# A change to a kernel

A Trainium2 kernel in raw Bass. Each change is traced through the code before it is run; then its result is given, and at the end why.

## The inputs

From the reference program:

~~~python
kernel_name = 'mk_conv_preact_d4_conv_nchw256_r4_1f32fe'
~~~

The reference program's inputs, by name, type and shape:

~~~text
x: float32 [16, 64, 16, 16]
L0_conv_pre_w: float32 [64, 64]
L0_conv_pre_b: float32 [64]
L0_conv_pre_gn_g: float32 [64]
L0_conv_pre_gn_b: float32 [64]
L0_conv_sp_w1: float32 [64, 16]
L0_conv_sp_b1: float32 [16]
L0_conv_sp_w2: float32 [16, 16]
L0_conv_sp_b2: float32 [16]
L0_conv_alpha_w: float32 [16, 24]
L0_conv_alpha_b: float32 [24]
L0_conv_mu_w: float32 [16, 24]
L0_conv_mu_b: float32 [24]
L0_conv_sigma_w: float32 [16, 24]
L0_conv_sigma_b: float32 [24]
L0_conv_mix_w: float32 [16, 24]
L0_conv_mix_b: float32 [24]
L0_conv_gate_w: float32 [16, 4]
L0_conv_gate_b: float32 [4]
L0_conv_post_w: float32 [64, 64]
L0_conv_post_b: float32 [64]
L0_conv_post_gn_g: float32 [64]
L0_conv_post_gn_b: float32 [64]
L1_conv_W_in: float32 [296, 64]
L1_conv_conv_w: float32 [160, 1, 3, 3]
L1_conv_conv_b: float32 [160]
L1_conv_dt_bias: float32 [8]
L1_conv_A_log: float32 [8]
L1_conv_D: float32 [8]
L1_conv_ln_g: float32 [128]
L1_conv_ln_b: float32 [128]
L1_conv_W_out: float32 [64, 128]
L2_conv_Wq: float32 [64, 64]
L2_conv_bq: float32 [64]
L2_conv_Wk: float32 [64, 64]
L2_conv_bk: float32 [64]
L2_conv_Wv: float32 [64, 64]
L2_conv_bv: float32 [64]
L2_conv_Wo: float32 [64, 64]
L2_conv_bo: float32 [64]
L3_conv_weight: float32 [64, 64, 3, 3]
L3_conv_bias: float32 [64]
L3_conv_off_w: float32 [18, 64, 3, 3]
L3_conv_off_b: float32 [18]
L3_conv_mask_w: float32 [9, 64, 3, 3]
L3_conv_mask_b: float32 [9]
~~~

## The kernel

This version passes the check below. Parts that the changes do not touch are left out, as marked.

~~~python
from contextlib import ExitStack
import numpy as np
import concourse.bass as bass
from concourse import mybir
F32 = mybir.dt.float32
BF16 = mybir.dt.bfloat16
ALU = mybir.AluOpType
ACT = mybir.ActivationFunctionType
AX = mybir.AxisListType
B, C, H, W = 16, 64, 16, 16
N = H * W
P = 128
NP = B // 2
EPS = 1e-5
G0, NB, S0 = 4, 6, 16
NPAR = 4 * NB + 1
POOLED = 2
DI, NH1, HD1, DS1 = 128, 8, 16, 16
HP, WP = H + 2, W + 2
W3 = 3
NH2, HD2 = 8, 8
NQ = B // 4
WEIGHED = (0, 2, 3, 5, 6, 7)
ONES_PAIR = 1.0019378662109375
def ds(start, size):
    return bass.ds(start, size)
def from_turn(n, first):
    return not isinstance(n, int) or n >= first
class Memory:
    semaphores = None
    def __init__(self, nc, name):
        self.nc, self.name, self.ctx = nc, name, ExitStack()
    def __enter__(self):
        self.ctx.__enter__()
        return self
    def __exit__(self, *a):
        return self.ctx.__exit__(*a)
    def sb(self, name, shape, dt=F32):
        return self.ctx.enter_context(self.nc.sbuf_tensor(f"{self.name}_{name}", shape, dt))
    def ps(self, name, shape, dt=F32):
        return self.ctx.enter_context(self.nc.psum_tensor(f"{self.name}_{name}", shape, dt))
    def sem(self, name):
        return Memory.semaphores.enter_context(self.nc.semaphore(f"{self.name}_{name}"))
    def sems(self, names):
        return [self.sem(n) for n in names.split()]
class Steps:
    def __init__(self, eng, sem, n=0):
        self.eng, self.sem, self.n = eng, sem, n
    def __call__(self, ins):
        ins.then_inc(self.sem, 1)
        self.n += 1
        self.eng.wait_ge(self.sem, self.n)
    def free(self, ins):
        ins.then_inc(self.sem, 1)
        self.n += 1
    def settle(self):
        self.eng.wait_ge(self.sem, self.n)
class NormSignals:
    def __init__(self, mem):
        self.own, self.stats_ready, self.mean_ready, self.sp_ready, self.spread_ready, self.var_ready, self.sd_ready = (
            mem.sems("norm_own norm_stats norm_mean norm_sp norm_spread norm_var norm_sd"))
        self.norms = self.own_steps = 0
        self.x_bn, self.x_stats = mem.sb("x_bn", [P, NP, 6]), mem.sem("x_stats")
class GroupNorm:
    def __init__(self, mem, signals, name, avg, mean, spread, of_x=0):
        self.signals = signals
        signals.norms += 1
        self.turn = signals.norms
        self.avg, self.mean, self.spread = avg, mean, spread
        self.of_x = of_x
        self.bn, self.mv = signals.x_bn if of_x else mem.sb(name + "_bn", [P, NP, 6]), mem.sb(name + "_mv", [P, NP, 2])
        self.d, self.sp, self.var, self.sd, self.scale, self.shift = (
            mem.sb(f"{name}_{n}", [P, NP]) for n in ("d", "sp", "var", "sd", "scale", "shift"))
# ... lines 74 to 106 left out
    def tensor(self, pe):
        on, turn = self.signals, self.turn
        pe.wait_ge(on.stats_ready, turn)
        pe.matmul(self.mean, self.avg[:], self.mv[:, :, 0], start=True, stop=True).then_inc(on.mean_ready, 1)
        pe.wait_ge(on.sp_ready, turn)
        pe.matmul(self.spread, self.avg[:], self.var[:], start=True, stop=True).then_inc(on.spread_ready, 1)
    def scalar(self, act):
        on, turn = self.signals, self.turn
        act.wait_ge(on.var_ready, turn)
        act.activation(self.sd[:], self.sp[:], ACT.Sqrt).then_inc(on.sd_ready, 1)
class Weights:
    def __init__(self, m, ins):
        shapes = [
            dict(w_pre=[P, P], avg8=[P, P], l0_vec=[P, 6], w_s1=[P, 32], b_s1=[32, 1], w_s2=[32, P], b_s2=[P, 1],
                 same_group=[P, P], w_par=[P, NPAR], b_par=[P, NPAR], w_post=[P, P]),
            dict(w_in=[P, DI + 32], w_z=[P, DI], w_dt=[P, 32], w_out=[P, C], w_out2=[P, P], ident=[P, P], center=[P, P],
                 ones=[P, C], quarter=[P, 4], l1_vec=[P, 7]),
            dict(w_q=[P, P], w_k=[P, P], w_v=[P, P], w_o=[P, 2, C], b_v=[P, P], l2_vec=[P, 3]),
            dict(w_off=[P, 6, 32], w_all=[P, 2 * W3 * W3 * C], sel=[P, 3, P], grid=[P, N], w_grid=[P, 32], l3_vec=[P, 3])]
        self.loaded = m.sems("loaded0 loaded1 loaded2 loaded3")
        self.tile = {name: m.sb(name, shape) for layer in shapes for name, shape in layer.items()}
        self.loads = [[(self.tile[name][:], ins[name]) for name in layer] for layer in shapes]
        cw = self.tile["conv_w"] = m.sb("conv_w", [P, 6, DI + 32])
        self.loads[1] += [(cw[C * e:C * e + C, 3 * k:3 * k + 3, :], ins["conv_w"][2 * k + e:2 * k + e + 1].broadcast_to([C, 3, DI + 32]))
                          for k, e in ((0, 0), (0, 1), (1, 0))]
    def load(self, sp, layers):
        for layer in layers:
            for dst, src in self.loads[layer]:
                sp.dma_start(dst, src).then_inc(self.loaded[layer], 16)
    def wait(self, eng, layer):
        eng.wait_ge(self.loaded[layer], 16 * len(self.loads[layer]))
    def named(self, names):
        return [self.tile[n] for n in names.split()]
def layer0(nc, ins, signals, weights, x, avg2, stacks):
    with Memory(nc, "L0") as m:
        w_pre, w_post, avg8, same_group, w_s1, w_s2, w_par, b_par, b_s1, b_s2, vec = weights.named(
            "w_pre w_post avg8 same_group w_s1 w_s2 w_par b_par b_s1 b_s2 l0_vec")
        xn, z = m.sb("xn", [P, NP, N]), m.sb("z", [P, NP, N])
# ... lines 145 to 161 left out
        (uu_ready, pooled_ready, e_ready, poly_ready, t_ready, t_used, norm2_ready, out_ready, added, odd_added) = m.sems(
            "uu_ready pooled_ready e_ready poly_ready t_ready t_used norm2_ready out_ready added odd_added")
        with nc.Block() as block:
            @block.gpsimd
            def _(pool):
                stacks.fill_q(pool, 0)
                stacks.fill_k(pool, 0)
                stacks.fill_q(pool, 1)
                pool.wait_ge(xn_ready, NP)
                stacks.fill_k(pool, 1)
                stacks.fill_q(pool, 2)
# ... lines 173 to 189 left out
                for p in range(1, NP, 2):
                    pool.wait_ge(out_ready, p + 1)
                    pool.tensor_tensor(x[:, p, :], x[:, p, :], xn[:, p, :], ALU.add).then_inc(odd_added, 1)
            @block.sync
            def _(sp):
                sp.dma_start(avg2[:], ins["avg2"]).then_inc(avg_in, 16)
                for h in range(2):
                    half = slice(4 * h, 4 * h + 4)
                    sp.dma_start(x[:, half], ins["x"].rearrange("(n e) c h w -> (e c) n (h w)", e=2)[:, half]).then_inc(x_in[h], 16)
                weights.load(sp, range(4))
            @block.vector
            def _(dve):
# ... lines 202 to 206 left out
                for p in range(NP):
                    dve.tensor_scalar(xn[:, p, :], x[:, p, :], gn_x.scale[:, p:p + 1], gn_x.shift[:, p:p + 1],
                                      ALU.mult, ALU.add).then_inc(xn_ready, 1)
                def y1_pair(p):
                    if p % 2 == 0:
                        dve.wait_ge(y1_ready, p // 2 + 1)
                    return y1[:, p, :]
# ... lines 214 to 259 left out
                def y2_pair(p):
                    dve.wait_ge(t_used, (p | 1) + 3)
                    return y2[:, p, :]
                gn_2.vector(dve, y2_pair, vec[:, 3:4], vec[:, 4:5], vec[:, 5:6])
                dve.sem_inc(norm2_ready, 1)
                for p in range(NP):
                    if p % 2 == 0:
                        dve.wait_ge(out_ready, p + 1)
                        dve.tensor_tensor(x[:, p, :], x[:, p, :], xn[:, p, :], ALU.add).then_inc(added, 1)
                        dve.wait_ge(added, p // 2 + 1)
                    else:
                        dve.wait_ge(odd_added, p // 2 + 1)
                    dve.bn_stats(signals.x_bn[:, p, :], x[:, p, :]).then_inc(signals.x_stats, 1)
            @block.tensor
            def _(pe):
# ... lines 275 to 277 left out
                for h in range(NP // 2):
                    pe.wait_ge(xn_ready, 2 * h + 2)
                    pe.matmul(y1[:, 2 * h:2 * h + 2, :], w_pre[:], xn[:, 2 * h:2 * h + 2, :], start=True, stop=True).then_inc(y1_ready, 1)
                gn_1.tensor(pe)
                pe.wait_ge(z_ready, NP)
# ... lines 283 to 299 left out
            def _(act):
# ... lines 301 to 317 left out
                with act.Fori(0, NP // 4) as i:
                    for turn in range(4):
                        k, q = 4 * i + turn, turn % 2
                        act.wait_ge(t_ready, k + 1)
                        for j in range(NB - POOLED):
                            act.activation(uu[:, q, j, :], z[:, ds(k, 1), :], ACT.Square, scale=inv[:, ds(k, 1), j],
                                           bias=minus_mu[:, ds(k, 1), j]).then_inc(uu_ready, 1)
                        act.wait_ge(uu_ready, (NB - POOLED) * (k + 1))
                        act.wait_ge(pooled_ready, 3 * k + 3)
# ... lines 327 to 332 left out
def pad_stack(pool, edge_ready, xpad, stack):
    pool.memset(xpad[:], 0.0).then_inc(edge_ready, 1)
    pool.wait_ge(edge_ready, 1)
    pool.memset(stack[C:P, :, H * WP + WP:HP * WP], 0.0).then_inc(edge_ready, 1)
def send_stack(sp, xpad_ready, stack_in, xpad, stack):
    for g in range(NQ):
        sp.wait_ge(xpad_ready, 2 * g + 2)
        src = xpad[:, 2 * g:2 * g + 2, :]
        dst = stack[:, 4 * g:4 * g + 4, :].rearrange("p (n e) s -> p n e s", e=2)
        for e in range(2):
            sp.dma_start(dst[0:C, :, e, :], src[C * e:C * e + C]).then_inc(stack_in[g], 16)
            sp.dma_start(dst[C:P, :, e, 0:(HP - 1) * WP], src[C * e:C * e + C, :, WP:HP * WP]).then_inc(stack_in[g], 16)
def image(stack, b, n=1):
    return stack[:, ds(b, n), :].rearrange("p n (r c) -> p n r c", c=WP)
def tap(stack, b, g, n=1):
    r, c = (0, g) if g < 3 else (2, g - 3)
    return image(stack, b, n)[:, :, r:r + H, c:c + W]
class Stacks:
    def __init__(self, m):
        self.k_st, self.q_st = m.sb("k_st", [P, NQ, 4, 2, 2, N], BF16), m.sb("q_st", [P, 2, NQ, 4, 2, 2, N], BF16)
        self.filled = m.sem("filled")
    def fill_q(self, pool, g):
        for h in range(2):
            pool.memset(self.q_st[:, h, g].rearrange("p a b c n -> p (a b c n)").bitcast(F32), 0.0).then_inc(self.filled, 1)
    def fill_k(self, pool, g):
        pool.memset(self.k_st[:, g].rearrange("p a b c n -> p (a b c n)").bitcast(F32), ONES_PAIR).then_inc(self.filled, 1)
def layer1(nc, ins, signals, weights, x, avg2):
    with Memory(nc, "L1") as m:
# ... lines 361 to 380 left out
        added, scaled, sd_ready = m.sems("added scaled sd_ready")
        with nc.Block() as block:
            @block.sync
            def _(sp):
                sp.wait_ge(edge_ready, 3)
                send_stack(sp, xpad_ready, stack_in, xpad, stack)
            @block.gpsimd
            def _(pool):
                pad_stack(pool, edge_ready, xpad, stack)
                pool.wait_ge(edge_ready, 2)
                pool.memset(cw[C:P, 3:6, :], 0.0).then_inc(edge_ready, 1)
                pool.wait_ge(edge_ready, 3)
                pool.memset(b_t[:], 0.0).then_inc(edge_ready, 1)
            @block.vector
            def _(dve):
# ... lines 396 to 423 left out
                def over_deviation(q):
                    dve.wait_ge(sd_ready, q + 1)
                    dve.reciprocal(sd[:], sd[:]).then_inc(scaled, 1)
                    dve.wait_ge(scaled, 2 * q + 1)
                    dve.tensor_tensor(sd[:], o[:], sd[:], ALU.mult).then_inc(scaled, 1)
                    dve.wait_ge(scaled, 2 * q + 2)
                def add(q):
                    x_quad = x[:, ds(2 * q, 2), :]
                    dve.scalar_tensor_tensor(out=x_quad, in0=sd[:], scalar=b_out[:], in1=x_quad, op0=ALU.add, op1=ALU.add).then_inc(added, 1)
                    dve.wait_ge(added, q + 1)
                    for h in range(2):
                        dve.bn_stats(signals.x_bn[:, ds(2 * q + h, 1), :].rearrange("p i s -> p (i s)"),
                                     x[:, ds(2 * q + h, 1), :].rearrange("p i s -> p (i s)")).then_inc(signals.x_stats, 1)
                def quad(q, first=False, last=False):
                    dve.tensor_copy(b_t[:, :, :, DS1:2 * DS1].rearrange("p h j k -> p (h j) k"),
                                    bt_all[:, ds(q, 1)].rearrange("p q h j k -> p (q h j) k")).then_inc(bt_copied, 1)
                    dve.wait_ge(xt_ready, q + 1)
                    for h in range(2):
# ... lines 442 to 474 left out
            def _(act):
# ... lines 476 to 485 left out
                def deviation(q):
                    act.wait_ge(o_copied, 2 * q + 4)
                    act.activation(sd[:], var[:], ACT.Sqrt).then_inc(sd_ready, 1)
                def quad(q, first):
                    act.wait_ge(conv_ready, 2 * q + 1)
                    act.wait_ge(y_ready, 2 * q + 2)
                    act.activation(xs[:], xs_ps[:], ACT.Silu, bias=vec[:, 0:1]).then_inc(acts_ready, 1)
                    act.wait_ge(conv_ready, 2 * q + 2)
                    act.activation(zs[:], z_ps[:], ACT.Silu).then_inc(acts_ready, 1)
                    if not first:
                        deviation(q - 1)
                    act.wait_ge(cen_y, q + 1)
                    act.activation(sq[:], t_y, ACT.Square).then_inc(sq_ready, 1)
                quad(0, True)
                with act.Fori(1, NQ) as q:
                    quad(q, False)
                act.wait_ge(added, NQ - 1)
                deviation(NQ - 1)
            @block.tensor
            def _(pe):
# ... lines 506 to 510 left out
                def conv_xs(q, start, stop):
                    for k in range(start, stop):
                        h, g = divmod(k, 6)
                        mm = pe.matmul(xs_ps[:, 2 * h:2 * h + 2, :], w_tap[:, g, 0:DI], tap(stack, 4 * q + 2 * h, g, 2),
                                       start=(g == 0), stop=(g == 5))
                    if stop == 12:
                        mm.then_inc(conv_ready, 1)
                def conv_bc(q):
                    for g in range(6):
                        for j in range(4):
                            mm = pe.matmul(z_ps[32 * j:32 * j + 32, q, :], w_tap[:, g, DI:DI + 32], tap(stack, 4 * q + j, g),
                                           start=(g == 0), stop=(g == 5))
                    return mm
                def proj_z(q):
                    for h in range(2):
                        mm = pe.matmul(z_ps[:, 2 * h:2 * h + 2, :], w_z[:], image(stack, 4 * q + 2 * h, 2)[:, :, 1:1 + H, 1:1 + W],
                                       start=True, stop=True)
                    mm.then_inc(conv_ready, 1)
                def quad(q, more):
                    pe.wait_ge(o_copied, 2 * q + 2)
                    pe.wait_ge(acts_ready, 2 * q + 1)
# ... lines 532 to 593 left out
def layer2(nc, ins, signals, weights, x, avg2, stacks):
    SLOTS = 8
    TOP = 6
    LOADS = 12 + 6
    with Memory(nc, "L2") as m:
        w_q, w_k, w_v, ident, w_o, b_v, vec = weights.named("w_q w_k w_v ident w_o b_v l2_vec")
        xn = m.sb("xn", [P, NP, N])
# ... lines 601 to 610 left out
        scratch = [nc.dram_tensor(f"L2_{n}_parts", (NQ, 3, 2, HD2, 4, 2, 2 * N), BF16, kind="Internal").ap() for n in "qk"]
# ... lines 612 to 619 left out
        with nc.Block() as block:
# ... lines 621 to 623 left out
                def store_parts(g):
                    for s in range(2):
                        sp.wait_ge(parts_ready, 2 * g + s + 1)
                        for b in range(2):
                            dst = scratch[s][g].rearrange("t e d p b n -> b (e d p) t n")[b]
                            sp.dma_start(dst, parts[C * b:C * b + C, g, s]).then_inc(stored[2 * g + s], 16)
# ... lines 630 to 646 left out
                def send_maxima(i, j):
                    n, b = 4 * i + j, j % 2
                    sp.wait_ge(m_ready, 2 * n + 2)
                    sp.sem_inc(passed, 1)
                    for h in range(2):
                        for t in range(2):
                            row = C * h + SLOTS * t + TOP
                            dst = q_st[row:row + 1, h, ds(i, 1), :, b, j // 2, :].rearrange("t i p s -> t (i p) s")
                            sp.dma_start(dst, m_parts[4 * h:4 * h + 4, b, t, :]).then_inc(m_stacked, 16)
                    sp.wait_ge(m_stacked, 64 * n + 192)
                    sp.sem_inc(passed, 1)
# ... lines 658 to 677 left out
            def _(pool):
# ... lines 679 to 687 left out
                with pool.Fori(0, NP) as i:
                    for b in range(2):
                        n = 2 * i + b
                        pool.wait_ge(ev_done, 2 * n + 2)
                        pool.tensor_copy(v_x[:, b, :, :, 0:HD2],
                                         v_all[:, ds(i, 1), :, b, :].rearrange("p i t (h d) -> p (i t) h d", d=HD2)).then_inc(v_x_ready, 1)
            @block.vector
            def _(dve):
                gn.vector(dve)
                for p in range(NP):
                    dve.tensor_scalar(xn[:, p, :], x[:, p, :], gn.scale[:, p:p + 1], gn.shift[:, p:p + 1],
                                      ALU.mult, ALU.add).then_inc(xn_ready, 1)
                step = Steps(dve, own)
                for g in range(NQ):
# ... lines 702 to 714 left out
                def largest(n, b, k):
                    if k == 0:
                        dve.wait_ge(mx_turned, n + 1)
                    dve.wait_ge(max_ps, 8 * n + k + 1)
                    head = 4 * (k % 2) + k // 2
                    dve.tensor_reduce(mx[:, b, :, head], ring[:, k % 2].rearrange("p (q s) -> p q s", q=2), AX.X, ALU.max).then_inc(max_read, 1)
                def split_max(n, b):
                    dve.wait_ge(mx_turned, n + 3)
                    dve.wait_ge(m_stacked, 64 * n + 64)
                    dve.tensor_scalar(m_parts[:, b, 0], m_ps[0:8, 0:N], -1.0, None, ALU.mult).then_inc(m_ready, 1)
                    dve.wait_ge(m_ready, 2 * n + 1)
                    dve.scalar_tensor_tensor(out=m_parts[:, b, 1], in0=m_ps[0:8, 0:N], scalar=-1.0, in1=m_parts[:, b, 0],
                                             op0=ALU.mult, op1=ALU.subtract).then_inc(m_ready, 1)
                def normalize(n):
                    dve.wait_ge(ctx_turned, n + 3)
                    cols = a_ps[:, :].rearrange("p (g q j k) -> p (g q) j k", g=2, q=2, j=4)
                    dve.reciprocal(ctx_r[:].rearrange("p (a j) -> p a j", j=4), cols[:, :, :, HD2]).then_inc(norm_own, 1)
                    dve.wait_ge(norm_own, n + 1)
                    for q in range(2):
                        dve.tensor_tensor(ctx_n[:, q].rearrange("p g (j d) -> p g j d", d=HD2), cols[:, q::2, :, 0:HD2],
                                                 ctx_r[:].rearrange("p (g q j) -> p g q j", g=2, q=2)[:, :, q, :].unsqueeze(3).broadcast_to([P, 2, 4, HD2]),
                                                 ALU.mult).then_inc(ctx_normed, 1)
                def take_back(n):
                    dve.wait_ge(ctx_back, n + 1)
                    dve.tensor_copy(ctx_c[:], a_ps[:, 0:P]).then_inc(ctx_copied, 1)
                def add(n, i, b):
                    half = slice(C * b, C * b + C)
                    dve.wait_ge(o_ready, n + 1)
                    dve.scalar_tensor_tensor(out=x[half, ds(i, 1), :], in0=a_ps[half, N:2 * N], scalar=vec[half, 2:3], in1=x[half, ds(i, 1), :],
                                             op0=ALU.add, op1=ALU.add).then_inc(o_added, 1)
                    if b == 1:
                        dve.wait_ge(o_added, n + 2)
                        dve.bn_stats(signals.x_bn[:, ds(i, 1), :].rearrange("p i s -> p (i s)"), x[:, ds(i, 1), :].rearrange("p i s -> p (i s)")).then_inc(signals.x_stats, 1)
                def turn(g, j, A, S, D):
                    n, i, b = 4 * g + j, 2 * g + j // 2, j % 2
# ... lines 750 to 762 left out
            def _(act):
# ... lines 764 to 776 left out
                def turn(g, j, A, S, D):
                    n, b = 4 * g + j, j % 2
                    c = n - 2
                    for k in range(8):
                        if A:
                            act.wait_ge(s_ready, 8 * c + k + 1)
                            if k in (0, 4):
                                act.wait_ge(ev_done, 2 * c + 3 + k // 4)
                            act.activation(e[:, k], ring[:, 2 + k % 2], ACT.Exp, scale=HD2 ** -0.5).then_inc(e_ready, 1)
                        if k == 1 and D:
                            act.wait_ge(ev_done, 2 * (c - 1) + 6)
                            act.wait_ge(ctx_turned, c)
                            act.activation(ctx[:, 1 - b], ctx_ps[:, 1 - b], ACT.Copy).then_inc(ctx_ready, 1)
                turns(act, turn, lag=2)
            @block.tensor
            def _(pe):
                gn.tensor(pe)
                weights.wait(pe, 2)
                for g in range(NQ):
                    pe.wait_ge(xn_ready, 2 * g + 2)
                    pe.matmul(ring[:, g], w_q[:], xn[:, 2 * g:2 * g + 2, :], start=True, stop=True).then_inc(q_ps_ready, 1)
                    pe.matmul(k_bank(g), w_k[:], xn[:, 2 * g:2 * g + 2, :], start=True, stop=True).then_inc(k_ps_ready, 1)
                for h in range(2):
                    pe.wait_ge(hi_ready, 4 * h + 4)
# ... lines 801 to 810 left out
                def largest(n, k, at):
                    h, p = k % 2, k // 2
                    g, j = at
                    pe.wait_ge(max_read, 8 * n + k + 1)
                    for q in range(2):
                        mm = pe.matmul(ring[:, k % 2, q * N:(q + 1) * N], q_st[:, h, ds(g, 1), p, j % 2, j // 2, q * P:(q + 1) * P], k_st[:, ds(g, 1), p, j % 2, j // 2, :],
                                       start=True, stop=True)
                    mm.then_inc(max_ps, 1)
                def scores(c, k, at):
                    p, t = k // 2, k % 2
                    g, j = at
                    if k == 0:
                        pe.wait_ge(m_stacked, 64 * c + 192)
                    pe.wait_ge(e_ready, 8 * c + k + 1)
                    pe.matmul(ring[:, 2 + k % 2], k_st[:, ds(g, 1), p, j % 2, j // 2, t * P:(t + 1) * P], q_st[:, :, ds(g, 1), p, j % 2, j // 2, :],
                              start=True, stop=True).then_inc(s_ready, 1)
                def context(c, b, g):
                    pe.wait_ge(e_ready, 8 * c + 4 * g + 6)
                    pe.wait_ge(v_x_ready, c + 1)
                    pe.wait_ge(ctx_ready, c + 1)
                    for t in range(2):
                        for j in range(4):
                            mm = pe.matmul(ctx_ps[32 * j:32 * j + 32, b, g * N:(g + 1) * N], v_x[:, b, t, 4 * g + j, :],
                                           e[:, 4 * g + 2 * (j // 2) + t, (j % 2) * N:(j % 2 + 1) * N], start=(t == 0), stop=(t == 1))
                    mm.then_inc(ev_done, 1)
# ... lines 836 to 873 left out
def turns(eng, turn, lag=0):
    for n in range(4):
        turn(0, n, n >= lag, n >= 1, n >= 3)
    with eng.Fori(1, NQ) as g:
        for j in range(4):
            turn(g, j, True, True, True)
    for j in range(3):
        turn(NQ, j, j < lag, j == 0, True)
def layer3(nc, ins, signals, weights, x, avg2):
    KK = 9
    TN = KK * N
    TW = 2 * KK * C // 3
    CH = 4
    THIRD = TN // 3
    with Memory(nc, "L3") as m:
        w_off, w_all, sel_f, grid, w_grid, vec = weights.named("w_off w_all sel grid w_grid l3_vec")
        sel = m.sb("sel", [P, 3, P], BF16)
        xpad, stack = m.sb("xpad", [P, NP, HP * WP]), m.sb("stack", [P, B, HP * WP])
        off, sig = m.sb("off", [P, NQ, N]), m.sb("sig", [P, NQ, N])
        hat, mask = m.sb("hat", [P, TN]), m.sb("mask", [C, TN])
        rest, parts = m.sb("rest", [P, 2, THIRD]), m.sb("parts", [P, 3, TN], BF16)
        hats = m.sb("hats", [P, 2, 2, TN], BF16)
        xn, t_sb = m.sb("xn", [P, 2, N]), m.sb("t_sb", [P, 2, 2, 2 * KK * C])
        cols, s = m.sb("cols", [P, 2, 2 * N]), m.sb("s", [P, 2, 2, 2 * N])
        row_ps, col_ps, acc = m.ps("row_ps", [P, 2, 2, 2 * N]), m.ps("col_ps", [P, 2, 2 * N]), m.ps("acc", [P, 2, 2 * N])
        off_ps = lambda g: row_ps[:, g // 2, g % 2, 0:N]
        gn = GroupNorm(m, signals, "gn", avg2, acc[:, 0, 0:NP], acc[:, 1, 0:NP], of_x=4)
        off_dram = nc.dram_tensor("L3_offsets", (B, 3 * KK, N), F32, kind="Internal").ap()
        (edge_ready, xpad_ready, sel_ready, off_conv, off_ready, off_stored, dist_ready, hat_ready, masked, hi_ready,
         rest_ready, mid_ready, parts_ready, mask_stored) = m.sems(
            "edge_ready xpad_ready sel_ready off_conv off_ready off_stored dist_ready hat_ready masked hi_ready "
            "rest_ready mid_ready parts_ready mask_stored")
        stack_in = m.sems("stack_in0 stack_in1 stack_in2 stack_in3")
        hat_in, mask_in = m.sems("hat_in0 hat_in1 hat_in2"), m.sems("mask_in0 mask_in1 mask_in2")
        (hats_in, xn_ready, row_ready, col_ready, col_read, s_ready, s_used, added, passed) = m.sems(
            "hats_in xn_ready row_ready col_ready col_read s_ready s_used added passed")
        def hat_split(eng):
            def weigh_hat(c, j):
                cut = slice(THIRD * j, THIRD * j + THIRD)
                eng.wait_ge(hat_ready, 3 * c + j + 1)
                eng.wait_ge(mask_in[j], 16 * c + 16)
                eng.tensor_tensor(hat[0:C, cut], hat[0:C, cut], mask[:, cut], ALU.mult).then_inc(masked, 1)
            def take_rest(c, j):
                cut = slice(THIRD * j, THIRD * j + THIRD)
                if from_turn(3 * c + j, 2):
                    eng.wait_ge(parts_ready, 3 * c + j - 1)
                eng.wait_ge(hi_ready, 3 * c + j + 1)
                eng.tensor_tensor(rest[:, j % 2], hat[:, cut], parts[:, 0, cut], ALU.subtract).then_inc(rest_ready, 1)
            def take_last(c, j):
                cut = slice(THIRD * j, THIRD * j + THIRD)
                eng.wait_ge(mid_ready, 3 * c + j + 1)
                eng.tensor_tensor(parts[:, 2, cut], rest[:, j % 2], parts[:, 1, cut], ALU.subtract).then_inc(parts_ready, 1)
            return ((weigh_hat, 0), (weigh_hat, 1), (take_rest, 0), (weigh_hat, 2), (take_rest, 1), (take_last, 0),
                    (take_rest, 2), (take_last, 1), (take_last, 2))
        with nc.Block() as block:
            @block.sync
            def _(sp):
# ... lines 931 to 933 left out
                def store_offsets(quads):
                    for j in range(4):
                        sp.dma_start(by_place[j, 0:2 * KK, quads], off[32 * j:32 * j + 2 * KK, quads]).then_inc(off_stored, 16)
                def store_masks(quads):
                    for j in range(4):
                        sp.dma_start(by_place[j, 2 * KK:, quads], sig[32 * j + 2 * KK:32 * j + 3 * KK, quads]).then_inc(mask_stored, 16)
                def load_positions(c, j):
                    taps = slice(KK * j // 3, KK * (j + 1) // 3)
                    for k in range(2):
                        src = off_dram[ds(CH * c, CH), KK * k:KK * k + KK][:, taps].rearrange("u r n -> u (r n)").unsqueeze(0).broadcast_to([H, CH, THIRD])
                        sp.dma_start(hat[C * k:C * k + C, THIRD * j:THIRD * j + THIRD], src).then_inc(hat_in[j], 16)
                def load_masks(c, j):
                    taps = slice(KK * j // 3, KK * (j + 1) // 3)
                    src = off_dram[ds(CH * c, CH), 2 * KK:][:, taps].rearrange("u r n -> u (r n)").unsqueeze(0).broadcast_to([H, CH, THIRD])
                    sp.dma_start(mask[:, THIRD * j:THIRD * j + THIRD], src).then_inc(mask_in[j], 16)
                def send_hats(n, b):
                    for k in range(2):
                        for e in range(2):
                            first = C * k + 2 * b + e
                            sp.dma_start(hats[C * k:C * k + 3 * H, b, e, :], parts[first:C * k + C:CH]).then_inc(hats_in, 16)
                    sp.wait_ge(hats_in, 64 * n + 64)
                    sp.sem_inc(passed, 1)
                def next_chunk(i, more):
                    sp.wait_ge(parts_ready, 3 * i + 6)
                    for b in range(2):
                        sp.wait_ge(s_used, KK * (2 * i + b) + 11)
                        send_hats(2 * i + 2 + b, b)
                        if more and b == 0:
                            for j in range(3):
                                load_positions(i + 2, j)
                                load_masks(i + 2, j)
# ... lines 965 to 990 left out
            def _(pool):
                pad_stack(pool, edge_ready, xpad, stack)
                with pool.Fori(1, B // CH) as c:
                    for hat_step, j in hat_split(pool):
                        hat_step(c, j)
            @block.vector
            def _(dve):
# ... lines 998 to 1000 left out
                    dst = xpad[:, p, :].rearrange("p (r c) -> p r c", c=WP)[:, 1:1 + H, 1:1 + W]
                    dve.tensor_scalar(dst, x[:, p, :].rearrange("p (r c) -> p r c", c=W), gn.scale[:, p:p + 1], gn.shift[:, p:p + 1],
                                      ALU.mult, ALU.add).then_inc(xpad_ready, 1)
                weights.wait(dve, 3)
                dve.tensor_copy(sel[:], sel_f[:]).then_inc(sel_ready, 1)
                def norm(n, b):
                    dve.tensor_scalar(xn[:, b, :], x[:, ds(n, 1), :], gn.scale[:, ds(n, 1)], gn.shift[:, ds(n, 1)], ALU.mult, ALU.add).then_inc(xn_ready, 1)
                norm(0, 0)
                norm(1, 1)
                for hat_step, j in hat_split(dve):
                    hat_step(0, j)
                dve.sem_inc(s_ready, 2)
                dve.sem_inc(added, 2)
                def sample(n, b, t, c):
                    u, q = KK * n + t, (b + t) % 2
                    dve.wait_ge(row_ready, u + 1)
                    dve.wait_ge(col_read, c + 1)
                    dve.wait_ge(s_used, u + 1)
                    dve.tensor_tensor(s[:, q], row_ps[:, q], cols[:, q:q + 1].broadcast_to([P, 2, 2 * N]), ALU.mult).then_inc(s_ready, 1)
                def pair(n, b, more, _):
                    for t in range(1, KK):
                        sample(n, b, t, 7 + 15 * n + col_step(t - 1, more))
                        if t == 4 and more > 1:
                            dve.wait_ge(col_ready, 15 * n + 6)
                            norm(n + 2, b)
                    if more:
                        sample(n + 1, 1 - b, 0, 7 + 15 * n + col_step(KK - 1, more))
                    dve.wait_ge(s_used, KK * n + KK + 2)
                    dve.scalar_tensor_tensor(out=x[:, ds(n, 1), :], in0=acc[:, b, 0:N], scalar=vec[:, 2:3], in1=x[:, ds(n, 1), :],
                                             op0=ALU.add, op1=ALU.add).then_inc(added, 1)
                sample(0, 0, 0, 6)
                pairs(dve, pair)
            @block.scalar
            def _(act):
# ... lines 1035 to 1040 left out
                def make_hat(c, j):
                    cut = slice(THIRD * j, THIRD * j + THIRD)
                    act.wait_ge(hat_in[j], 32 * c + 32)
                    act.activation(hat[:, cut], hat[:, cut], ACT.Abs, bias=vec[:, 1:2]).then_inc(dist_ready, 1)
                    act.wait_ge(dist_ready, 3 * c + j + 1)
                    act.activation(hat[:, cut], hat[:, cut], ACT.Relu, bias=1.0, scale=-1.0).then_inc(hat_ready, 1)
                def take_first(c, j):
                    cut = slice(THIRD * j, THIRD * j + THIRD)
                    act.wait_ge(masked, 3 * c + j + 1)
                    if from_turn(c, 1):
                        act.wait_ge(hats_in, 128 * c)
                    act.activation(parts[:, 0, cut], hat[:, cut], ACT.Copy).then_inc(hi_ready, 1)
                def take_second(c, j):
                    cut = slice(THIRD * j, THIRD * j + THIRD)
                    act.wait_ge(rest_ready, 3 * c + j + 1)
                    act.activation(parts[:, 1, cut], rest[:, j % 2], ACT.Copy).then_inc(mid_ready, 1)
                def take_cols(v, c, q, r):
                    act.wait_ge(col_ready, c + 1)
                    act.wait_ge(s_ready, v + 1)
                    act.activation(cols[:, q], col_ps[:, r], ACT.Copy).then_inc(col_read, 1)
                def take_t(b, c, k, r):
                    act.wait_ge(col_ready, c + 1)
                    act.activation(t_sb[:, b, k // 3, ds(k % 3 * TW, TW)], col_ps[:, r, 0:TW], ACT.Copy).then_inc(col_read, 1)
                for hat_step, j in ((make_hat, 0), (make_hat, 1), (take_first, 0), (make_hat, 2), (take_first, 1), (take_second, 0),
                                    (take_first, 2), (take_second, 1), (take_second, 2)):
                    hat_step(0, j)
                for k in range(6):
                    take_t(0, k, k, k % 2)
                take_cols(0, 6, 0, 0)
                hat_steps = {1: (make_hat, 0), 2: (make_hat, 1), 3: (take_first, 0), 4: (make_hat, 2), 5: (take_first, 1),
                             6: (take_second, 0), 7: (take_first, 2), 8: (take_second, 1), 10: (take_second, 2)}
                def pair(n, b, more, chunk):
                    for t in range(KK):
                        loc = col_step(t, more)
                        c, r = 7 + 15 * n + loc, (1 + b + loc) % 2
                        if t < KK - 1 or more:
                            take_cols(KK * n + t + 1, c, (b + t + 1) % 2, r)
                        if t in WEIGHED and more:
                            if t == 0:
                                act.wait_ge(s_used, KK * n + 2)
                            take_t(1 - b, c + 1, WEIGHED.index(t), 1 - r)
                        if more > 1 and KK * b + t in hat_steps:
                            hat_step, j = hat_steps[KK * b + t]
                            hat_step(chunk, j)
                pairs(act, pair)
            @block.tensor
            def _(pe):
                gn.tensor(pe)
                weights.wait(pe, 3)
                for g in range(NQ):
                    pe.wait_ge(stack_in[g], 64)
                    for k in range(6):
                        for j in range(4):
                            mm = pe.matmul(off_ps(g)[32 * j:32 * j + 32], w_off[:, k, :], tap(stack, 4 * g + j, k), start=(k == 0), stop=False)
                    for j in range(4):
                        mm = pe.matmul(off_ps(g)[32 * j:32 * j + 32], w_grid[:], grid[:], start=False, stop=True)
                    mm.then_inc(off_conv, 1)
                pe.sem_inc(s_used, 2)
                def weigh(b, c, k, r):
                    if from_turn(c, 2):
                        pe.wait_ge(col_read, c - 1)
                    pe.matmul(col_ps[:, r, 0:TW], xn[:, b, k // 3 * P:(k // 3 + 1) * P], w_all[:, k % 3 * TW:(k % 3 + 1) * TW],
                              start=True, stop=True).then_inc(col_ready, 1)
                def spread(v, b, t, c, r):
                    q = (b + t) % 2
                    rows, columns = (hats[C * k:C * k + 3 * H, b, :, t * N:(t + 1) * N] for k in range(2))
                    pe.wait_ge(s_ready, v + 1)
                    for h in range(2):
                        mm = pe.matmul(row_ps[:, q, h], sel[0:3 * H, h], rows, start=True, stop=True)
                    mm.then_inc(row_ready, 1)
                    pe.wait_ge(col_read, c - 1)
                    pe.matmul(col_ps[:, r], sel[C:C + 3 * H, 2], columns, start=True, stop=True).then_inc(col_ready, 1)
                def samples(n, b, t):
                    u, q = KK * n + t, (b + t) % 2
                    pe.wait_ge(s_ready, u + 3)
                    if t == 0:
                        pe.wait_ge(added, n + 1)
                        pe.wait_ge(col_read, 15 * n + 6)
                    for h in range(2):
                        for e in range(2):
                            mm = pe.matmul(acc[C * e:C * e + C, b, 0:N], t_sb[:, b, h, (KK * e + t) * C:(KK * e + t + 1) * C],
                                           s[:, q, h, e * N:(e + 1) * N], start=(t == 0 and h == 0), stop=(t == KK - 1 and h == 1))
                    mm.then_inc(s_used, 1)
                pe.wait_ge(xn_ready, 1)
                for k in range(6):
                    weigh(0, k, k, k % 2)
                pe.wait_ge(off_ready, 2 * NQ)
                pe.wait_ge(sel_ready, 1)
                pe.wait_ge(hats_in, 64)
                spread(0, 0, 0, 6, 0)
                def pair(n, b, more, _):
                    for t in range(KK):
                        loc = col_step(t, more)
                        c, r = 7 + 15 * n + loc, (1 + b + loc) % 2
                        if t < KK - 1:
                            spread(KK * n + t + 1, b, t + 1, c, r)
                        elif more:
                            pe.wait_ge(hats_in, 64 * n + 128)
                            spread(KK * n + KK, 1 - b, 0, c, r)
                        if t in WEIGHED and more:
                            if t == 0:
                                pe.wait_ge(xn_ready, n + 2)
                            weigh(1 - b, c + 1, WEIGHED.index(t), 1 - r)
                        samples(n, b, t)
                pairs(pe, pair)
def col_step(t, more):
    return t + sum(w < t for w in WEIGHED) if more else t
def pairs(eng, pair):
    with eng.Fori(0, NP // 2 - 1) as i:
        for b in range(2):
            pair(2 * i + b, b, 2, i + 1)
    pair(NP - 2, 0, 1, None)
    pair(NP - 1, 1, 0, None)
def program(nc, ins, out, layers=4):
    Memory.semaphores = ExitStack()
    with Memory.semaphores, Memory(nc, "all") as m:
# ... lines 1157 to 1169 left out
        with nc.Block() as block:
            @block.sync
            def _(sp):
                sp.dma_start(out.rearrange("(n e) c h w -> (e c) n (h w)", e=2), x[:]).then_inc(x_out, 16)
                sp.wait_ge(x_out, 16)
def two_blocks(a):
    r, c = a.shape
    out = np.zeros((2 * r, 2 * c), a.dtype)
    out[:r, :c], out[r:, c:] = a, a
    return out
def lay_out(a):
# ... lines 1181 to 1187 left out
    t["l0_vec"] = np.stack([np.tile(a["L0_conv_" + n], 2) for n in names], 1)
    t["w_s1"] = two_blocks(a["L0_conv_sp_w1"])
    t["b_s1"] = np.tile(a["L0_conv_sp_b1"], 2)[:, None]
    t["w_s2"] = np.tile(two_blocks(a["L0_conv_sp_w2"]), (1, G0))
    t["b_s2"] = np.tile(a["L0_conv_sp_b2"], 2 * G0)[:, None]
# ... lines 1193 to 1202 left out
    t["w_in"] = np.tile(w[:, DI:2 * DI + 2 * DS1], (2, 1))
    t["w_dt"] = np.concatenate([np.pad(w[:, 2 * DI + 2 * DS1:], ((0, 0), (0, 32 - NH1))), none[:, :32]])
    t["w_out"], t["w_out2"] = a["L1_conv_W_out"].T, np.tile(a["L1_conv_W_out"].T, (1, 2))
# ... lines 1206 to 1209 left out
    heads = lambda v: np.tile(np.pad(v, (0, 32 - NH1)), 4)
    cb = a["L1_conv_conv_b"]
    t["l1_vec"] = np.stack([cb[:DI], np.tile(cb[DI:], 4), np.repeat(a["L1_conv_D"], HD1), a["L1_conv_ln_g"], a["L1_conv_ln_b"],
                            heads(a["L1_conv_dt_bias"]), heads(a["L1_conv_A_log"])], 1)
    t["conv_w"] = a["L1_conv_conv_w"][:, 0].transpose(1, 2, 0)
    order = np.arange(C).reshape(4, 2, HD2).transpose(1, 2, 0).reshape(C)
    t["w_q"], t["w_k"], t["w_v"] = two_blocks(a["L2_conv_Wq"][order].T), two_blocks(a["L2_conv_Wk"][order].T), two_blocks(a["L2_conv_Wv"].T)
    t["w_o"] = two_blocks(a["L2_conv_Wo"].T).reshape(P, 2, C)
    t["b_v"] = np.tile(a["L2_conv_bv"], (P, 2))
    t["l2_vec"] = np.stack([np.tile(v, 2) for v in (a["L2_conv_bq"][order], a["L2_conv_bk"][order], a["L2_conv_bo"])], 1)
    w = np.concatenate([a["L3_conv_off_w"][0::2], a["L3_conv_off_w"][1::2], a["L3_conv_mask_w"]])
    w_off = np.zeros((2, C, 2, W3, 32), f)
    w_off[0, :, :, :, :27] = w[:, :, 0::2].transpose(1, 2, 3, 0)
    w_off[1, :, 0, :, :27] = w[:, :, 1].transpose(1, 2, 0)
    t["w_off"] = w_off.reshape(P, 6, 32)
    t["w_all"] = two_blocks(a["L3_conv_weight"].transpose(1, 2, 3, 0).reshape(C, -1))
    bias = np.concatenate([a["L3_conv_off_b"][0::2], a["L3_conv_off_b"][1::2], a["L3_conv_mask_b"]])
    t["l3_vec"] = np.stack([np.tile(np.pad(bias, (0, 32 - 27)), 4), -(part % C // 4).astype(f), np.tile(a["L3_conv_bias"], 2)], 1)
    k, r = np.divmod(part, 3)
    col = part[None, :]
    rows = [(part[:, None] < 48) & (k[:, None] == 8 * h + col // W) for h in range(2)]
    k = (part - 64) // 3
    t["sel"] = np.stack(rows + [(part[:, None] >= 64) & (part[:, None] < 112) & (k[:, None] == col % W)], 1).astype(f)
    tap_y, tap_x = np.divmod(np.arange(9), 3)
    pos_y, pos_x = np.divmod(np.arange(N), W)
    t["grid"] = np.concatenate([np.stack([pos_y, pos_x, np.ones(N)]), np.zeros((P - 3, N))]).astype(f)
    w_grid = np.zeros((P, 32), f)
    w_grid[0, :9], w_grid[1, 9:18], w_grid[2, :18] = 1, 1, np.concatenate([tap_y, tap_x]) - 1
    t["w_grid"] = w_grid
    t["b_par"] = np.tile(np.repeat(b, 16, 0), (2, 1))
    return t
def kernel(**inputs):
# ... lines 1242 to 1245 left out
    for name, a in lay_out({k: np.asarray(v) for k, v in inputs.items()}).items():
        a = np.ascontiguousarray(a)
        arrays[f"in_{name}"] = a
        ins[name] = nc.dram_tensor(f"in_{name}", a.shape, mybir.dt.from_np(a.dtype), kind="ExternalInput").ap()
    out = nc.dram_tensor("out_x", (B, C, H, W), F32, kind="ExternalOutput").ap()
# ... lines 1251 to 1254 left out
~~~

## The check

Each version is built for the chip and then run in the instruction-level simulator with its race detector on. The run must end, and the outputs must be finite and agree with the reference within bounds. A version can fail by a data race, a semaphore race, a deadlock, NaN or inf, wrong values, a read of memory that it has not written, or a refusal by the build. The simulator fills memory that was never written with NaN and refuses most reads of bytes that still belong to an earlier tile. The race detector takes semaphore waits and drains, with what follows from them, as order. Queue order serves between TensorE's matmuls and transposes, except in the row-tile case below; on another engine it does not order a compute instruction's write after an earlier compute instruction's read, whatever the distance. It also counts as data races, when nothing orders them, two engines on one PSUM bank and 32-partition quadrant, reads included; two matmuls from different row tiles of one tiling mode into one bank and quadrant; and two Pool instructions in which different Q7 cores both read or both write the same 16 partitions, the cores being counted from each operand's start partition. A wait on an engine's compute instruction covers its earlier compute instructions. Most reads of SBUF or PSUM bytes last written under another tensor's name are refused, padding included.

## Change 1, to the kernel above

~~~diff
--- before.py
+++ after.py
@@ -20,7 +20,7 @@
 W3 = 3
 NH2, HD2 = 8, 8
 NQ = B // 4
-WEIGHED = (0, 2, 3, 5, 6, 7)
+WEIGHED = (1, 2, 3, 5, 6, 7)
 ONES_PAIR = 1.0019378662109375
 def ds(start, size):
     return bass.ds(start, size)
@@ -122,7 +122,7 @@
             dict(w_in=[P, DI + 32], w_z=[P, DI], w_dt=[P, 32], w_out=[P, C], w_out2=[P, P], ident=[P, P], center=[P, P],
                  ones=[P, C], quarter=[P, 4], l1_vec=[P, 7]),
             dict(w_q=[P, P], w_k=[P, P], w_v=[P, P], w_o=[P, 2, C], b_v=[P, P], l2_vec=[P, 3]),
-            dict(w_off=[P, 6, 32], w_all=[P, 2 * W3 * W3 * C], sel=[P, 3, P], grid=[P, N], w_grid=[P, 32], l3_vec=[P, 3])]
+            dict(w_off=[P, 6, 32], w_all=[P, W3 * W3 * C], sel=[P, 3, P], grid=[P, N], w_grid=[P, 32], l3_vec=[P, 3])]
         self.loaded = m.sems("loaded0 loaded1 loaded2 loaded3")
         self.tile = {name: m.sb(name, shape) for layer in shapes for name, shape in layer.items()}
         self.loads = [[(self.tile[name][:], ins[name]) for name in layer] for layer in shapes]
@@ -882,7 +882,7 @@
 def layer3(nc, ins, signals, weights, x, avg2):
     KK = 9
     TN = KK * N
-    TW = 2 * KK * C // 3
+    TW = KK * C // 3
     CH = 4
     THIRD = TN // 3
     with Memory(nc, "L3") as m:
@@ -905,8 +905,8 @@
             "rest_ready mid_ready parts_ready mask_stored")
         stack_in = m.sems("stack_in0 stack_in1 stack_in2 stack_in3")
         hat_in, mask_in = m.sems("hat_in0 hat_in1 hat_in2"), m.sems("mask_in0 mask_in1 mask_in2")
-        (hats_in, xn_ready, row_ready, col_ready, col_read, s_ready, s_used, added, passed) = m.sems(
-            "hats_in xn_ready row_ready col_ready col_read s_ready s_used added passed")
+        (hats_in, xn_ready, row_ready, col_ready, col_read, s_ready, s_used, added, passed, first_ready, first_read) = m.sems(
+            "hats_in xn_ready row_ready col_ready col_read s_ready s_used added passed first_ready first_read")
         def hat_split(eng):
             def weigh_hat(c, j):
                 cut = slice(THIRD * j, THIRD * j + THIRD)
@@ -1007,8 +1007,13 @@
                     dve.tensor_scalar(xn[:, b, :], x[:, ds(n, 1), :], gn.scale[:, ds(n, 1)], gn.shift[:, ds(n, 1)], ALU.mult, ALU.add).then_inc(xn_ready, 1)
                 norm(0, 0)
                 norm(1, 1)
+                def take_first_image(b, w, k):
+                    dve.wait_ge(first_ready, w + 1)
+                    dve.tensor_copy(t_sb[:, b, k // 3, ds(k % 3 * TW, TW)], acc[:, b, N:N + TW]).then_inc(first_read, 1)
                 for hat_step, j in hat_split(dve):
                     hat_step(0, j)
+                for k in range(6):
+                    take_first_image(0, k, k)
                 dve.sem_inc(s_ready, 2)
                 dve.sem_inc(added, 2)
                 def sample(n, b, t, c):
@@ -1020,6 +1025,9 @@
                 def pair(n, b, more, _):
                     for t in range(1, KK):
                         sample(n, b, t, 7 + 15 * n + col_step(t - 1, more))
+                        if t - 1 in WEIGHED and more:
+                            k = WEIGHED.index(t - 1)
+                            take_first_image(1 - b, 6 * n + 6 + k, k)
                         if t == 4 and more > 1:
                             dve.wait_ge(col_ready, 15 * n + 6)
                             norm(n + 2, b)
@@ -1060,7 +1068,7 @@
                     act.activation(cols[:, q], col_ps[:, r], ACT.Copy).then_inc(col_read, 1)
                 def take_t(b, c, k, r):
                     act.wait_ge(col_ready, c + 1)
-                    act.activation(t_sb[:, b, k // 3, ds(k % 3 * TW, TW)], col_ps[:, r, 0:TW], ACT.Copy).then_inc(col_read, 1)
+                    act.activation(t_sb[:, b, k // 3, ds(KK * C + k % 3 * TW, TW)], col_ps[:, r, 0:TW], ACT.Copy).then_inc(col_read, 1)
                 for hat_step, j in ((make_hat, 0), (make_hat, 1), (take_first, 0), (make_hat, 2), (take_first, 1), (take_second, 0),
                                     (take_first, 2), (take_second, 1), (take_second, 2)):
                     hat_step(0, j)
@@ -1076,7 +1084,7 @@
                         if t < KK - 1 or more:
                             take_cols(KK * n + t + 1, c, (b + t + 1) % 2, r)
                         if t in WEIGHED and more:
-                            if t == 0:
+                            if t == WEIGHED[0]:
                                 act.wait_ge(s_used, KK * n + 2)
                             take_t(1 - b, c + 1, WEIGHED.index(t), 1 - r)
                         if more > 1 and KK * b + t in hat_steps:
@@ -1096,11 +1104,16 @@
                         mm = pe.matmul(off_ps(g)[32 * j:32 * j + 32], w_grid[:], grid[:], start=False, stop=True)
                     mm.then_inc(off_conv, 1)
                 pe.sem_inc(s_used, 2)
-                def weigh(b, c, k, r):
+                def weigh(b, w, c, k, r):
+                    if from_turn(w, 1):
+                        pe.wait_ge(first_read, w)
                     if from_turn(c, 2):
                         pe.wait_ge(col_read, c - 1)
-                    pe.matmul(col_ps[:, r, 0:TW], xn[:, b, k // 3 * P:(k // 3 + 1) * P], w_all[:, k % 3 * TW:(k % 3 + 1) * TW],
-                              start=True, stop=True).then_inc(col_ready, 1)
+                    for e, out in ((0, acc[:, b, N:N + TW]), (1, col_ps[:, r, 0:TW])):
+                        rows = slice(C * e, C * e + C)
+                        mm = pe.matmul(out, xn[rows, b, k // 3 * P:(k // 3 + 1) * P], w_all[rows, k % 3 * TW:(k % 3 + 1) * TW],
+                                       start=True, stop=True)
+                        mm.then_inc((first_ready, col_ready)[e], 1)
                 def spread(v, b, t, c, r):
                     q = (b + t) % 2
                     rows, columns = (hats[C * k:C * k + 3 * H, b, :, t * N:(t + 1) * N] for k in range(2))
@@ -1116,6 +1129,7 @@
                     if t == 0:
                         pe.wait_ge(added, n + 1)
                         pe.wait_ge(col_read, 15 * n + 6)
+                        pe.wait_ge(first_read, 6 * n + 6)
                     for h in range(2):
                         for e in range(2):
                             mm = pe.matmul(acc[C * e:C * e + C, b, 0:N], t_sb[:, b, h, (KK * e + t) * C:(KK * e + t + 1) * C],
@@ -1123,7 +1137,7 @@
                     mm.then_inc(s_used, 1)
                 pe.wait_ge(xn_ready, 1)
                 for k in range(6):
-                    weigh(0, k, k, k % 2)
+                    weigh(0, k, k, k, k % 2)
                 pe.wait_ge(off_ready, 2 * NQ)
                 pe.wait_ge(sel_ready, 1)
                 pe.wait_ge(hats_in, 64)
@@ -1138,9 +1152,11 @@
                             pe.wait_ge(hats_in, 64 * n + 128)
                             spread(KK * n + KK, 1 - b, 0, c, r)
                         if t in WEIGHED and more:
-                            if t == 0:
+                            k = WEIGHED.index(t)
+                            if k == 0:
                                 pe.wait_ge(xn_ready, n + 2)
-                            weigh(1 - b, c + 1, WEIGHED.index(t), 1 - r)
+                                pe.wait_ge(added, n + 2)
+                            weigh(1 - b, 6 * n + 6 + k, c + 1, k, 1 - r)
                         samples(n, b, t)
                 pairs(pe, pair)
 def col_step(t, more):
@@ -1222,7 +1238,7 @@
     w_off[0, :, :, :, :27] = w[:, :, 0::2].transpose(1, 2, 3, 0)
     w_off[1, :, 0, :, :27] = w[:, :, 1].transpose(1, 2, 0)
     t["w_off"] = w_off.reshape(P, 6, 32)
-    t["w_all"] = two_blocks(a["L3_conv_weight"].transpose(1, 2, 3, 0).reshape(C, -1))
+    t["w_all"] = np.tile(a["L3_conv_weight"].transpose(1, 2, 3, 0).reshape(C, -1), (2, 1))
     bias = np.concatenate([a["L3_conv_off_b"][0::2], a["L3_conv_off_b"][1::2], a["L3_conv_mask_b"]])
     t["l3_vec"] = np.stack([np.tile(np.pad(bias, (0, 32 - 27)), 4), -(part % C // 4).astype(f), np.tile(a["L3_conv_bias"], 2)], 1)
     k, r = np.divmod(part, 3)
~~~

### Trace

1. The hunks in order.
 - `WEIGHED` moves its first slot from t=0 to t=1.
 - `w_all` becomes [P, 576], and `TW` goes from 384 to 192.
 - Semaphores `first_ready` and `first_read` are added.
 - VectorE gains `take_first_image`, which copies `acc[:, b, N:N + TW]` to `t_sb[:, b, k // 3, k%3*TW..]`, six times before the loop and six per pair.
 - ScalarE `take_t` writes at offset `KK * C`, and its `s_used` wait is keyed to `WEIGHED[0]`.
 - TensorE `weigh` becomes two K=64 matmuls, image 0 into `acc` columns 256..447 and image 1 into `col_ps`.
 - `samples` waits `first_read`, and the first weigh waits `added >= n+2`.
 - `w_all` data is tiled rather than block-diagonal.

2. Shapes. KK*C=576, TW=192, three cuts. `t_sb` is [P,2,2,1152]; image 0 fills 0..575 and image 1 fills 576..1151. `samples` reads `(KK * e + t) * C`, so e=0 and e=1 match the two halves. Formerly the block-diagonal layout gave columns 0..575 for image 0 and 576..1151 for image 1, in the same order, so values agree. `xn[rows, b, P-slice]` has 64 partitions as stationary with M=128; the moving operand is `w_all[rows]` with 192 columns. Both start at partition 0 or 64, so they are legal. `acc` is [P,2,512] fp32, one bank per b; columns 256..447 fit in the bank.

3. Row tiles: e=0 uses rows 0..63, e=1 uses rows 64..127, with outputs in different banks (acc bank b, col_ps bank r). Could two matmuls of different row tiles meet in one bank and quadrant? The e=1 write to `col_ps[r]` is neighboured by `spread`'s `sel[C:C + 3 * H, 2]`, with 48 rows from partition 64 and M=128. That goes to col_ps of the other r in the same t: `spread` uses r, weigh 1-r. The next use of a bank passes `col_read >= c-1`, which means the matmul two steps before was read by ScalarE and so is finished. Any col_ps pair in one bank is thereby ordered.

4. The acc bank is harder. Weigh e=0 (row tile 0..63, 128 output partitions) writes bank 1-b. `samples` writes bank b with K=128 (full rows). Weigh for pair n writes bank 1-b during pair n; samples of pair n+1 write bank 1-b later. Before them stands `first_read >= 6*n+6` for the new n, so all weighs have been read. Samples of pair n-1 in bank 1-b precede the weighs; the wait `added >= n+2` requires VectorE to have added pair n-1 (initial 2, so added = 2+n after pairs 0..n-1). That add waits `s_used >= KK*(n-1)+KK+2`, i.e. all samples of n-1 finished. Ordered.

5. PSUM bits: weigh's `start=True` clears bits in the whole bank 1-b. Is an accumulation open there? Samples of n-1 are over, and those of n+1 start with start=True on t=0,h=0. Each e lies in its own quadrants. After weighs end, samples run; the weighed data at 256..447 is already read. No loss.

6. Engine conflicts on bank 1-b: VectorE `take_first_image` reads bank 1-b after `first_ready >= w+1`; the next weigh waits `first_read >= w`. For w=6n+6+k, that covers the preceding copy 6n+5+k. VectorE's add of pair n-1 reads bank 1-b, before weigh by `added`. The add of pair n reads bank b, while the PE may start samples of n+1 in bank 1-b, which differs. Weighs of pair n+1 target bank b and wait `added >= n+3`, after the add of n.
 GroupNorm uses acc banks 0 and 1 in columns 0..7: mean is read by DVE before the norms, and `xn_ready >= 1` for the first weighs follows DVE's gn work. The left-out `vector` presumably reads both before producing scale and shift; since `norm(0,0)` is issued after and depends on them, an increment there covers DVE's earlier instructions. Prologue weighs touch bank 0 only.

7. Deadlock at the prologue: PE weigh k waits `first_read >= k`; DVE issues its copies after the `hat_split(dve)` steps. Those depend on `hat_ready` from ScalarE, `hi_ready` and `mid_ready`, all in ScalarE's prologue before `take_t`. Do these need PE beyond convs? Positions come from offsets stored after `off_conv`, before PE's weighs. ScalarE's hats wait on `hat_in`, from sync, needing `off_ready` stores. No dependence on weighs is visible. Then DVE copies, ScalarE `take_t`, and PE `col_read >= c-1` proceed together. Afterwards `s_ready` gets 2, and `take_cols(0,6)` needs `s_ready >= 1`: fine.

8. Deadlock in the steady loop, n=0, b=0. PE t=0: spread(1), samples(0,0,0): `s_ready >= 3` from sample(0,0,0), `added >= 1`, `col_read >= 6`, `first_read >= 6`; all met. t=1: loc = col_step(1)=1 + sum(w<1)=1, so c=8. Was numbering kept consistent? With WEIGHED (1,2,3,5,6,7): t=0 loc 0; t=1 loc 1 with weigh 2; t=2 loc 3, weigh 4; t=3 loc 5, weigh 6; t=4 loc 7; t=5 loc 8, weigh 9; t=6 loc 10; t=7 loc 12; weigh 13; t=8 loc 14. Total 15.
 DVE: pair t=1 does sample(t=1, c of t-1=0); t=2 sample with col_step(1), then `t-1=1 in WEIGHED` copies k=0. PE at t=1: spread(2), weigh k=0, samples(1). DVE sample 2 needs row 2, issued before the weigh; then the copy needs weigh 0. PE t=2: spread(3) waits `s_ready >= v+1` with v=3, i.e. 4, meaning samples 0 and 1 done (2+2). Then weigh k=1 waits `first_read >= 7`: DVE copy after sample 2, whose waits are `row_ready >= 3`, `col_read` of spread 2 and `s_used >= 3` (sample 0 consumed). All earlier on PE. No cycle.
 For weigh k=0 at t=1 of pair n: `added >= n+2` requires DVE's add of n-1, which DVE issues after sample(n,·,0) and `s_used >= 9n+2`; samples of n-1 are already issued. Closed.

9. DVE's `norm(n + 2, b)` at t==4 waits `col_ready >= 15*n + 6`. It rewrites xn[b], read by weighs of pair n-1 for pair n. The weigh's last k=5 has c = 7+15(n-1)+13 = 15n+5, so col_ready 15n+6 is its e=1 matmul. The e=0 matmul precedes it in TensorE program order, and MATMULs complete in order. Good for both.

10. `t_sb` WAR: DVE copies into t_sb[1-b] while pair n-1's samples must have ended. The copy waits `first_ready >= w+1`, after a weigh that followed `added >= n+2`; this covers samples n-1. For n=0 the weigh targets t_sb[1], untouched. ScalarE: `act.wait_ge(s_used, KK*n + 2)` at t=1, n=1 is 11 = 2+9: all of pair 0. Closed.
 `samples` RAW: e=0 by `first_read >= 6n+6`, e=1 by `col_read >= 15n+6`; for n=1 that is 21. Take_t k=5 has c=20 and is the 21st read, provided ScalarE reads in c order. It does: in t=7, take_cols at 19, then take_t at 20.

11. Semaphore races: `first_ready` is raised only by PE, `first_read` only by DVE, both in queue order. `added`: DVE only, including `sem_inc(added, 2)` after the copies. PE waits `added >= 2` at n=0. Fine.

12. Does DVE lack a wait between writing `t_sb` and a neighbour? Copy and sample touch different buffers. `s[q]` is written by sample after `s_used >= u+1`. Unaffected.
 `take_first_image` in pair NP-2 has more=1 and w=6*6+6+k=42..47; PE matches. Pair NP-1 has none. In the loop, `from_turn(w,1)` with a symbolic w returns True; at w=6 it waits 6, met.

13. Row-tile check around e=0 versus e=1 of successive weighs: e=0 to acc bank 1-b, then the next e=0 in the same row tile. `row_ps` spread is `sel[0:48]`, a K=48 row group from 0, in its own banks. Samples' K=128 in bank b beside weigh's K=64 in bank 1-b: separate. PSUM count: row_ps 4, col_ps 2, acc 2 = 8 banks, unchanged. SBUF shrinks by 2304 bytes.

14. Build and load: `w_all` has [P,576] in the tile and (128,576) in `np.tile(..., (2,1))`. Legal. Parts of `vector`, `kernel` and `program` are left out; nothing printed makes them depend on TW. The riskiest new access is weigh e=0 into `acc[:, 1-b]`, closed by `pe.wait_ge(added, n + 2)`; the copy side is closed by `pe.wait_ge(first_read, w)`. No fault was found; the forecast is a pass.

Verdict before the run: it passes the check (chance of passing: 83 in 100).

### Result

The version passed the check. It also gave the right result on a Trainium2 chip.

## Why change 1 passed

A near version deadlocked:

~~~text
DeadlockException: Deadlock detected!
simulate(): machine quiescent with 29 timeline(s) still parked — deadlock:
  core 0 I-4308: parked on SemWait { wait: SyncWait { sync_type: semaphore, id: 229, ant_name: Some("L3_parts_ready"), wait_mode: sem_ge_imm, wait_value: Some(3), wait_reg: None }, receive_overhead_ns: 0 }
  core 0 I-4541: parked on SemWait { wait: SyncWait { sync_type: semaphore, id: 250, ant_name: Some("L3_first_ready"), wait_mode: sem_ge_imm, wait_value: Some(3), wait_reg: None }, receive_overhead_ns: 7 }
[cut]
~~~

From that version to this one:

~~~diff
--- before.py
+++ after.py
@@ -1011,8 +1011,8 @@
                     dve.wait_ge(first_ready, w + 1)
                     dve.tensor_copy(t_sb[:, b, k // 3, ds(k % 3 * TW, TW)], acc[:, b, N:N + TW]).then_inc(first_read, 1)
+                for hat_step, j in hat_split(dve):
+                    hat_step(0, j)
                 for k in range(6):
                     take_first_image(0, k, k)
-                for hat_step, j in hat_split(dve):
-                    hat_step(0, j)
                 dve.sem_inc(s_ready, 2)
                 dve.sem_inc(added, 2)
~~~

It could most easily have broken in VectorE's prologue order, where `for hat_step, j in hat_split(dve):` now stands ahead of `take_first_image(0, k, k)`. The code alone gives the rule: a queue parked on a wait cannot reach its later increment.

TensorE's `weigh` for k=2 waits `col_read` >= 1, from `if from_turn(c, 2)`. ScalarE's first increment of `col_read` is in `take_t`, queued after its nine hat steps. Those include `take_first`, which waits `masked` >= 1, raised by VectorE's `weigh_hat`. In the passing order VectorE runs the hat steps first. These wait on `hat_ready`, `mask_in`, `hi_ready`, `mid_ready` and, in the last `take_rest`, on `parts_ready` from VectorE's own earlier `take_last`, and no printed line makes any of these depend on a weigh.

The near version put the six copies first. Weighs k=0 and k=1 need no `col_read`, so `first_ready` reaches 2. The copy for k=2 waits `first_ready` >= 3, exactly the value at which I-4541 is parked. The cycle is then copy, weigh, `take_t`, `take_first`, `weigh_hat`, copy. I-4308, parked on `L3_parts_ready` at 3, fits: `take_last` is also behind the copies; it is likely the sync queue waiting to send hats. The other parked timelines are cut.

The trace in hindsight. Step 7 decided it: it places the copies after `hat_split(dve)` and finds that the hat steps need no weigh. It omits the reverse link, ScalarE's `take_first` waiting on `masked` from VectorE, which is what makes the opposite order deadlock. Recounts hold: pair offsets 0, 1, 3, 5, 7, 8, 10, 12, 14; last weigh c=15n+5; `w` 42 to 47 in pair NP-2; 2304 bytes less for `w_all`. Step 14 ranks the steady-loop `added` wait as riskiest, while the near run broke in the prologue. Step 6's GroupNorm reads ("presumably") and step 7's offset stores rested on left-out lines; the pass settles both for the simulator, and the chip gave the right result.

To carry over. When a copy that frees a PSUM buffer moves to another engine's prologue, trace each wait back through all queues: here the matmul's other wait led through ScalarE to work queued on the copying engine itself, which had to stand ahead of the copies.
